# A change to a kernel

A Trainium2 kernel in raw Bass. Each change is traced through the code before it is run; then its result is given, and at the end why.

## The inputs

From the reference program:

~~~python
kernel_name = 'mk_metaformer_d1_conv_nchw256_59b277'
_drawn_inputs = setup_inputs
def setup_inputs(seed: int = 0):
    np.random.seed(seed)
    _w = jnp.asarray
    def _rec_inputs():
        import jax
        import jax.numpy as jnp
        _gk = jax.random.key(seed)
        x = -0.000929 + 1 * jax.random.normal(jax.random.fold_in(_gk, 1), (4, 256, 32, 32), jnp.float32)
        return x
    x = _rec_inputs()
    def _L0_conv_setup():
        import jax, jax.numpy as jnp
        import numpy as np
        RATE_NUM = 8
        MAX_RATE = 256
        C = 256
        key = jax.random.key(seed)
        k1, k2, k3, k4 = jax.random.split(key, 4)
        B, H, W = (4, 32, 32)
        x = jax.random.normal(k1, (B, MAX_RATE, H, W), dtype=jnp.float32)
        indexes = jax.random.randint(k2, (B * H * W,), 0, RATE_NUM, dtype=jnp.int64)
        std = np.sqrt(1.0 / 3.0) / np.sqrt(C)
        weight = jax.random.normal(k3, (RATE_NUM, MAX_RATE, C), dtype=jnp.float32) * std
        bound = 1.0 / np.sqrt(RATE_NUM)
        bias = jax.random.uniform(k4, (RATE_NUM, C), dtype=jnp.float32, minval=-bound, maxval=bound)
        return {'x': x, 'indexes': indexes, 'weight': weight, 'bias': bias}
    _L0_conv_all = _L0_conv_setup()
    _L0_conv_in = {k: v for k, v in _L0_conv_all.items() if k in ('indexes', 'weight', 'bias', )}
    del _L0_conv_all
    def _L0_ffn_setup():
        import jax, jax.numpy as jnp
        import numpy as np
        D_MODEL = 256
        N_EXPERTS = 16
        HIDDEN = 512
        SCALE = 0.02
        key = jax.random.key(seed)
        ks = jax.random.split(key, 5)
        x = jax.random.normal(ks[0], (4, 8192, D_MODEL), dtype=jnp.float32)
        gate_w = jax.random.normal(ks[1], (D_MODEL, N_EXPERTS), dtype=jnp.float32) * SCALE
        gate_b = jnp.zeros((N_EXPERTS,), dtype=jnp.float32)
        w1 = jax.random.normal(ks[2], (N_EXPERTS, D_MODEL, HIDDEN), dtype=jnp.float32) * SCALE
        w2 = jax.random.normal(ks[3], (N_EXPERTS, D_MODEL, HIDDEN), dtype=jnp.float32) * SCALE
        w3 = jax.random.normal(ks[4], (N_EXPERTS, HIDDEN, D_MODEL), dtype=jnp.float32) * SCALE
        return {'x': x, 'gate_w': gate_w, 'gate_b': gate_b, 'w1': w1, 'w2': w2, 'w3': w3}
    _L0_ffn_all = _L0_ffn_setup()
    _L0_ffn_in = {k: v for k, v in _L0_ffn_all.items() if k in ('gate_w', 'gate_b', 'w1', 'w2', 'w3', )}
    del _L0_ffn_all
    return {
        "x": x,
        "L0_conv_indexes": _L0_conv_in["indexes"],
        "L0_conv_weight": _L0_conv_in["weight"],
        "L0_conv_bias": _L0_conv_in["bias"],
        "L0_ffn_gate_w": _L0_ffn_in["gate_w"],
        "L0_ffn_gate_b": _L0_ffn_in["gate_b"],
        "L0_ffn_w1": _L0_ffn_in["w1"],
        "L0_ffn_w2": _L0_ffn_in["w2"],
        "L0_ffn_w3": _L0_ffn_in["w3"],
    }
def setup_inputs(seed=0):
    import zlib
    import numpy as np
    out = dict(_drawn_inputs(seed))
    spreads = {'L0_ffn_gate_b': (0.0, 0.8)}
    factors = {'L0_ffn_gate_w': 4.275, 'L0_ffn_w1': 3.938, 'L0_ffn_w2': 3.893, 'L0_ffn_w3': 3.893}
    for name, (base, spread) in spreads.items():
        noise = np.random.default_rng([zlib.crc32(name.encode()), seed]).standard_normal(out[name].shape)
        drawn = base * np.exp(spread * noise) if base else spread * noise
        out[name] = jnp.asarray(drawn.astype(out[name].dtype))
    for name, factor in factors.items():
        out[name] = (out[name] * factor).astype(out[name].dtype)
    return out
~~~

## The kernel

This version passes the check below. Parts that the changes do not touch are left out, as marked.

~~~python
from contextlib import ExitStack
import concourse.bass as bass
from concourse import mybir
F32 = mybir.dt.float32
I32 = mybir.dt.int32
U32 = mybir.dt.uint32
ALU = mybir.AluOpType
ACT = mybir.ActivationFunctionType
AX = mybir.AxisListType
P = 128
B, C, L = 4, 256, 1024
TOK = B * L
R = 8
E, HID = 16, 512
CC = C // P
HC = HID // P
TA = TOK // P
SB = (TOK - R) // P + R
SE = (2 * TOK - E) // P + E
CAP = TOK + P
ROW = C + 4
RING = 2
WE = 2 * CC * HID + HC * C
INVALID = 1.0e6
EPS_C, EPS_T = 1e-6, 1e-5
class Step:
    def __init__(self, n, h, p):
        self.n, self.h, self.p = n, h, p
def need(eng, sem, value):
    if isinstance(value, int) and value <= 0:
        return
    eng.wait_ge(sem, value)
def pipeline(eng, steps, unroll, lead, lag, body):
    def iteration(base, u):
        def at(k):
            d, p = divmod(u - k, unroll)
            if isinstance(base, int):
                n = base * unroll + u - k
                return Step(n, base + d, p) if 0 <= n < steps else None
            return Step(base * unroll + (u - k), base + d, p)
        body(at)
    first = -(-lag // unroll) + 1
    last = (steps - lead) // unroll
    for i in range(-lead, first * unroll):
        iteration(i // unroll, i % unroll)
    if last > first:
        with eng.Fori(first, last) as h:
            for u in range(unroll):
                iteration(h, u)
    for i in range(max(last, first) * unroll, steps + lag):
        iteration(i // unroll, i % unroll)
def metaformer_layer(nc, x, indexes, conv_w, conv_b, gate_w, gate_b, w1, w2, w3, out):
    with ExitStack() as ctx:
        def sb(name, shape, dt=F32):
            return ctx.enter_context(nc.sbuf_tensor(name, shape, dt))
        def psum(name, shape):
            return ctx.enter_context(nc.psum_tensor(name, shape, F32))
        def sem(name):
            return ctx.enter_context(nc.semaphore(name))
        def scratch(name, rows, cols):
            return nc.dram_tensor(name, (rows, cols), F32, kind="Internal").ap()
# ... lines 62 to 65 left out
        ident = sb("ident", [P, P])
        before = sb("before", [P, P])
        ones = sb("ones", [P, P])
# ... lines 69 to 76 left out
        eps_c = sb("eps_c", [P, 1])
        eps_t = sb("eps_t", [P, 1])
        cw = sb("cw", [P, CC, R, C])
        cb = sb("cb", [1, R, C])
        gw = sb("gw", [P, CC, E])
        gb = sb("gb", [P, E])
        ring = sb("ring", [P, RING, WE])
        idx_i = sb("idx_i", [TA, P], I32)
        idx_f = sb("idx_f", [TA, P])
        idx_t = sb("idx_t", [P, TA, 1])
# ... lines 87 to 106 left out
        c_cmp = sb("c_cmp", [P, SB, R])
        c_sel = sb("c_sel", [P, SB])
        c_sel_i = sb("c_sel_i", [P, SB], I32)
        x_in = sb("x_in", [P, 4, CC, P])
        a_row = sb("a_row", [P, 8, ROW])
        a_pi = sb("a_pi", [P, 8, 1], I32)
        a_st = sb("a_st", [P, 8, 6])
        a_mv = sb("a_mv", [P, 8, 2])
        a_sd = sb("a_sd", [P, 8, 1])
        b_row = sb("b_row", [P, 4, ROW])
# ... lines 117 to 140 left out
        e_t2 = sb("e_t2", [P, E], I32)
        e_tf = sb("e_tf", [P, E])
        e_inc = sb("e_inc", [P, E])
        e_inc_i = sb("e_inc_i", [P, E], I32)
        e_cmp = sb("e_cmp", [P, SE, E])
        e_cmt = sb("e_cmt", [P, SE, E])
        e_of = sb("e_of", [P, SE])
        e_clip = sb("e_clip", [P, SE])
        e_st = sb("e_st", [P, SE])
        e_j = sb("e_j", [P, SE])
        e_real = sb("e_real", [P, SE])
        e_j2 = sb("e_j2", [P, SE])
        e_adr = sb("e_adr", [P, SE])
        e_ad2 = sb("e_ad2", [P, SE])
        e_clip_i = sb("e_clip_i", [P, SE], I32)
        e_slot_i = sb("e_slot_i", [P, SE], I32)
        e_adr_i = sb("e_adr_i", [P, SE], I32)
        f_row = sb("f_row", [P, 4, ROW])
        f_k1 = sb("f_k1", [P, 4, 1])
        f_sg = sb("f_sg", [P, 4, 1])
        f_ds = sb("f_ds", [P, 4, 1])
        f_di = sb("f_di", [P, 4, 1], I32)
        f_th = sb("f_th", [P, 4, 1])
        f_g = sb("f_g", [P, 4, 1])
        f_xT = sb("f_xT", [P, 2, C])
        f_sil = sb("f_sil", [P, 2, HID])
        f_hid = sb("f_hid", [P, 2, HID])
        f_hT = sb("f_hT", [P, 2, HID])
        f_y = sb("f_y", [P, 4, C])
        t_tok = sb("t_tok", [P, TA, C])
        o_y1 = sb("o_y1", [P, 4, C])
        o_y2 = sb("o_y2", [P, 4, C])
        o_s = sb("o_s", [P, 4, C])
        o_r = sb("o_r", [P, 4, C])
        o_T = cw[:, 0].rearrange("p r n -> p (r n)").rearrange("p (b c t l) -> p b c t l", b=2, c=CC, t=4)
        ps_x = [psum(f"ps_x{i}", [P, 512]) for i in range(2)]
        ps_c = [psum(f"ps_c{i}", [P, 512]) for i in range(2)]
# ... lines 178 to 180 left out
        ps_h1, ps_h2, ps_hT = ps_t[0], ps_t[1], ps_g
# ... lines 182 to 184 left out
        cw_in, gw_in = sem("cw_in"), sem("gw_in")
# ... lines 186 to 205 left out
        totals, et = sem("totals"), sem("et")
        pads_known, table_known = sem("pads_known"), sem("table_known")
        pads_sent = sem("pads_sent")
        w_in = [sem(f"w_in{i}") for i in range(RING)]
        w_ready = sem("w_ready")
        f_in = [sem(f"f_in{i}") for i in range(4)]
        f_kd, f_sgd, f_dsd, f_did = sem("f_kd"), sem("f_sgd"), sem("f_dsd"), sem("f_did")
        f_thd, f_gd = sem("f_thd"), sem("f_gd")
        f_xtr, f_xcp, f_h1d, f_h2d = sem("f_xtr"), sem("f_xcp"), sem("f_h1d"), sem("f_h2d")
        f_sild, f_hidd, f_htr, f_hcp = sem("f_sild"), sem("f_hidd"), sem("f_htr"), sem("f_hcp")
        f_ymm, f_yd = sem("f_ymm"), sem("f_yd")
        f_sent = [sem(f"f_sent{i}") for i in range(4)]
        t_back = sem("t_back")
# ... lines 219 to 221 left out
        def value(eng, n):
            return n if isinstance(n, int) else nc.snap(n, engines=[eng.engine])
        def own_wait(eng):
            eng.wait_ge(consts, 1)
        x_v = x.rearrange("b (c p) h w -> b p c (h w)", p=P)
        out_v = out.rearrange("b (c p) h w -> b p c (h w)", p=P)
        w1_ring = ring[:, :, 0:CC * HID].rearrange("p s (c n) -> p s c n", c=CC)
        w2_ring = ring[:, :, CC * HID:2 * CC * HID].rearrange("p s (c n) -> p s c n", c=CC)
        w3_ring = ring[:, :, 2 * CC * HID:WE].rearrange("p s (c n) -> p s c n", c=HC)
        w1_v = w1.rearrange("e (c p) n -> e p c n", p=P)
        w2_v = w2.rearrange("e (c p) n -> e p c n", p=P)
        w3_v = w3.rearrange("e (c p) n -> e p c n", p=P)
        block = ctx.enter_context(nc.Block())
        @block.sync
        def _(sp):
            sp.dma_start(idx_i[:], indexes.rearrange("(t p) -> t p", p=P)).then_inc(idx_in, 16)
            def load_x(b, t, n, h):
                if not isinstance(n, int) or n >= 4:
                    need(sp, a_tr, n - 3)
                sp.dma_start(x_in[:, t % 4], x_v[b, :, :, t * P:(t + 1) * P]).then_inc(x_ready[t % 4], 16)
            for t in range(4):
                load_x(0, t, t, 0)
            for c in range(CC):
                sp.dma_start(cw[:, c], conv_w[:, c * P:(c + 1) * P, :].rearrange("r p n -> p r n")).then_inc(cw_in, 16)
            sp.dma_start(cb[:], conv_b.rearrange("(a r) n -> a r n", a=1)).then_inc(cw_in, 16)
            sp.dma_start(gw[:], gate_w.rearrange("(c p) e -> p c e", p=P)).then_inc(gw_in, 16)
            sp.dma_start(gb[:], gate_b.rearrange("(a e) -> a e", a=1).to_broadcast([P, E])).then_inc(gw_in, 16)
            sp.wait_ge(consts, 1)
# ... lines 250 to 258 left out
            with sp.Fori(1, B) as b:
                for t in range(8):
                    load_x(b, t, b * 8 + t, b * 2 + t // 4)
            def load_expert(e, slot):
                sp.dma_start(w1_ring[:, slot], w1_v[e]).then_inc(w_in[slot], 16)
                sp.dma_start(w2_ring[:, slot], w2_v[e]).then_inc(w_in[slot], 16)
                sp.dma_start(w3_ring[:, slot], w3_v[e]).then_inc(w_in[slot], 16)
            for e in range(RING):
                load_expert(e, e)
            for i in range(8):
                sp.wait_ge(a_sent[i], 16 * (TA // 8))
            def conv_rows_in(at):
                j = at(-3)
                if j:
                    need(sp, b_tsum, j.n - 3)
                    need(sp, b_took, j.n - 3)
                    sp.dma_start(b_row[:, j.p], conv_rows[bass.ds(j.n * P, P), :]).then_inc(b_in[j.p], 16)
                j = at(0)
                if j:
                    need(sp, b_tsum, j.n + 1)
                    sp.dma_start(t_rows[bass.ds(j.n * P, P), :], b_t[:, j.p]).then_inc(t_out[j.p], 16)
            pipeline(sp, SB, 4, 3, 0, conv_rows_in)
            for e in range(RING):
                sp.wait_ge(w_in[e], 48)
                sp.sem_inc(w_ready, 1)
            sp.wait_ge(table_known, 1)
            with sp.Fori(1, E // RING) as q:
                for u in range(RING):
                    last = sp.value_load(e_inc_i[0:1, bass.ds(q * RING + (u - RING), 1)], min_val=1, max_val=SE)
                    sp.wait_ge(f_ymm, last)
                    load_expert(bass.ds(q * RING + u, 1), u)
                    sp.wait_ge(w_in[u], q * 48 + 48)
                    sp.sem_inc(w_ready, 1)
            for i in range(4):
                sp.wait_ge(f_sent[i], 16 * ((SE + 3 - i) // 4))
            def y_in(at):
                j = at(-3)
                if j:
                    need(sp, o_rd, j.n - 3)
                    sp.dma_start(o_y1[:, j.p], y_rows[bass.ds(j.n * P, P), :]).then_inc(o_in[j.p], 16)
                    sp.dma_start(o_y2[:, j.p], y_rows[bass.ds(j.n * P + TOK, P), :]).then_inc(o_in[j.p], 16)
            pipeline(sp, TA, 4, 3, 0, y_in)
        @block.gpsimd
        def _(pool):
# ... lines 303 to 329 left out
            def scatter_conv(at):
                j = at(2)
                if j:
                    done = value(pool, j.n + 1)
                    own_wait(pool)
                    pool.wait_ge(a_copied, done)
                    pool.wait_ge(a_meta, done)
                    pool.indirect_dma_start(
                        out=conv_rows,
                        out_offset=bass.IndirectOffsetOnAxis(ap=a_pi[:, j.p], axis=0),
                        in_=a_row[:, j.p], in_offset=None).then_inc(a_sent[j.p], 16)
# ... lines 341 to 357 left out
            for e in range(E + 1):
                pool.indirect_dma_start(
                    out=ffn_rows, out_offset=bass.IndirectOffsetOnAxis(ap=e_pad[:, e:e + 1], axis=0),
                    in_=pad_row[:], in_offset=None).then_inc(pads_sent, 16)
            for i in range(4):
                pool.wait_ge(t_out[i], 16 * ((SB + 3 - i) // 4))
            def scatter_y(at):
                j = at(1)
                if j:
                    done = value(pool, j.n + 1)
                    own_wait(pool)
                    pool.wait_ge(f_did, done)
                    pool.wait_ge(f_yd, done)
                    pool.indirect_dma_start(
                        out=y_rows, out_offset=bass.IndirectOffsetOnAxis(ap=f_di[:, j.p], axis=0),
                        in_=f_y[:, j.p], in_offset=None, bounds_check=2 * TOK - 1,
                        oob_is_err=False).then_inc(f_sent[j.p], 16)
            for t in range(TA):
                pool.indirect_dma_start(
                    out=t_tok[:, t], out_offset=None, in_=t_rows,
                    in_offset=bass.IndirectOffsetOnAxis(ap=c_pos_i[:, t:t + 1], axis=0)).then_inc(t_back, 16)
            pipeline(pool, SE, 4, 0, 1, scatter_y)
        @block.tensor
        def _(pe):
            pe.wait_ge(consts, 18)
            pe.wait_ge(rt, 1)
            pe.transpose(ps_x[0][:, 0:TA], idx_f[:], ident[0:TA, 0:TA]).then_inc(idx_tr, 1)
            pe.wait_ge(rt, 3)
            hot = c_one[:].rearrange("p t r -> p (t r)")
            pe.matmul(ps_c[0][:, 0:TA * R], before[:], hot, start=True, stop=True)
            pe.matmul(ps_t[0][:, 0:TA * R], ones[:], hot, start=True, stop=True).then_inc(rank_c, 1)
            def transpose_x(at):
                j = at(0)
                if j:
                    pe.wait_ge(x_ready[j.p], j.h * 16 + 16)
                    need(pe, a_copied, j.n - 1)
                    for c in range(CC):
                        last = pe.transpose(ps_x[j.p % 2][:, c * P:(c + 1) * P],
                                            x_in[:, j.p, c], ident[:])
                    last.then_inc(a_tr, 1)
# ... lines 398 to 401 left out
            def conv_and_gate(at):
                j = at(0)
                if j:
                    r = pe.value_load(c_sel_i[0:1, bass.ds(j.n, 1)], min_val=0, max_val=R - 1)
                    acc = ps_c[j.p % 2][:, 0:C]
                    need(pe, b_tsum, j.n - 1)
                    pe.matmul(acc, ones[0:1, :], cb[:, bass.ds(r, 1), :].rearrange("p a n -> p (a n)"),
                              start=True, stop=False)
                    pe.wait_ge(b_xcp, j.n + 1)
                    for c in range(CC):
# ... lines 412 to 450 left out
            pe.matmul(ps_r[:, 0:E], ones[:], b_acc[:, (SB - 1) % 4], start=True,
                      stop=True).then_inc(totals, 1)
            pe.wait_ge(table_known, 1)
            pe.wait_ge(b_tsum, SB)
            def expert(at):
                j = at(-1)
                if j:
                    pe.wait_ge(f_in[j.p], j.h * 16 + 16)
                    need(pe, f_xcp, j.n - 1)
                    for c in range(CC):
                        last = pe.transpose(ps_x[j.p % 2][:, c * P:(c + 1) * P],
                                            f_row[:, j.p, c * P:(c + 1) * P], ident[:])
                    last.then_inc(f_xtr, 1)
                j = at(0)
                if j:
                    e = pe.value_load(e_clip_i[0:1, bass.ds(j.n, 1)], min_val=0, max_val=E - 1)
                    slot = pe.value_load(e_slot_i[0:1, bass.ds(j.n, 1)], min_val=0, max_val=RING - 1)
                    pe.wait_ge(w_ready, e + 1)
                    pe.wait_ge(f_xcp, j.n + 1)
                    need(pe, f_sild, j.n)
                    for c in range(CC):
                        last = pe.matmul(ps_h1[:], f_xT[:, j.p % 2, c * P:(c + 1) * P],
                                         w1_ring[:, bass.ds(slot, 1), c].rearrange("p a n -> p (a n)"),
                                         start=(c == 0), stop=(c == CC - 1))
                    last.then_inc(f_h1d, 1)
                i = at(1)
                if i:
                    pe.wait_ge(f_hidd, i.n + 1)
                    need(pe, f_hcp, i.n)
                    for c in range(HC):
                        last = pe.transpose(ps_hT[:, c * P:(c + 1) * P], f_hid[:, i.p % 2, c * P:(c + 1) * P], ident[:])
                    last.then_inc(f_htr, 1)
                if j:
                    need(pe, f_hidd, j.n)
                    for c in range(CC):
                        last = pe.matmul(ps_h2[:], f_xT[:, j.p % 2, c * P:(c + 1) * P],
                                         w2_ring[:, bass.ds(slot, 1), c].rearrange("p a n -> p (a n)"),
                                         start=(c == 0), stop=(c == CC - 1))
                    last.then_inc(f_h2d, 1)
                if i:
                    slot_i = pe.value_load(e_slot_i[0:1, bass.ds(i.n, 1)], min_val=0, max_val=RING - 1)
                    pe.wait_ge(f_hcp, i.n + 1)
                    need(pe, f_yd, i.n - 1)
                    for c in range(HC):
                        last = pe.matmul(ps_c[i.p % 2][:, 0:C], f_hT[:, i.p % 2, c * P:(c + 1) * P],
                                         w3_ring[:, bass.ds(slot_i, 1), c].rearrange("p a n -> p (a n)"),
                                         start=(c == 0), stop=(c == HC - 1))
                    last.then_inc(f_ymm, 1)
            pipeline(pe, SE, 4, 1, 1, expert)
            def transpose_out(at):
                j = at(0)
                if j:
                    pe.wait_ge(o_rd, j.n + 1)
                    need(pe, o_cp, j.n - 1)
                    for c in range(CC):
                        last = pe.transpose(ps_t[j.p % 2][:, c * P:(c + 1) * P],
                                            o_r[:, j.p, c * P:(c + 1) * P], ident[:])
                    last.then_inc(o_tr, 1)
            pipeline(pe, TA, 4, 0, 0, transpose_out)
        @block.scalar
        def _(act):
# ... lines 512 to 553 left out
                    need(act, b_rstd, j.n - 3)
                    nc.scalar.activation(b_sd[:, j.p], b_mv[:, j.p, 1:2], ACT.Sqrt, bias=eps_t[:]).then_inc(b_std, 1)
            pipeline(act, SB, 4, 1, 2, rows_b)
            act.wait_ge(table_known, 1)
            act.wait_ge(pads_sent, 16 * (E + 1))
            for i in range(4):
                act.wait_ge(b_sent[i], 32 * ((SB + 3 - i) // 4))
            def expert_act(at):
                j = at(-2)
                if j:
                    adr = act.value_load(e_adr_i[0:1, bass.ds(j.n, 1)], min_val=0, max_val=E * CAP)
                    need(act, f_xtr, j.n - 3)
                    need(act, f_did, j.n - 3)
                    need(act, f_thd, j.n - 3)
                    act.dma_start(f_row[:, j.p], ffn_rows[bass.ds(adr, P), :]).then_inc(f_in[j.p], 16)
                j = at(0)
                if j:
                    act.wait_ge(f_h1d, j.n + 1)
                    need(act, f_hidd, j.n - 1)
                    nc.scalar.activation(f_sil[:, j.p % 2], ps_h1[:], ACT.Silu).then_inc(f_sild, 1)
                    act.wait_ge(f_sgd, j.n + 1)
                    need(act, f_gd, j.n - 3)
                    nc.scalar.activation(f_th[:, j.p], f_row[:, j.p, C + 3:C + 4], ACT.Tanh,
                                         scale=f_sg[:, j.p]).then_inc(f_thd, 1)
                j = at(1)
                if j:
                    act.wait_ge(f_htr, j.n + 1)
                    need(act, f_ymm, j.n - 1)
                    nc.scalar.copy(f_hT[:, j.p % 2], ps_hT[:]).then_inc(f_hcp, 1)
            pipeline(act, SE, 4, 2, 1, expert_act)
            def out_tile(j, buf, group_before):
                act.wait_ge(o_tr, j.n + 1)
                if j.p == 0 and group_before is not None:
                    act.wait_ge(o_out[buf], group_before)
                nc.scalar.copy(o_T[:, buf, :, j.p],
                               ps_t[j.p % 2][:, 0:C].rearrange("p (c l) -> p c l", c=CC)
                               ).then_inc(o_cp, 1)
            def image(b):
                for buf in range(2):
                    for p in range(4):
                        h = b * 2 + buf
                        before_it = None if isinstance(b, int) and b == 0 else b * 16
                        out_tile(Step(h * 4 + p, h, p), buf, before_it)
                    act.wait_ge(o_cp, b * 8 + (4 * buf + 4))
                    act.dma_start(out_v[b, :, :, buf * 512:(buf + 1) * 512],
                                  o_T[:, buf].rearrange("p c t l -> p c (t l)")).then_inc(o_out[buf], 16)
# ... lines 600 to 605 left out
        def _(dve):
# ... lines 607 to 688 left out
            def rows_b(at):
# ... lines 690 to 758 left out
                if g:
                    dve.wait_ge(b_cn, g.n + 1)
                    need(dve, b_ac, g.n)
                    need(dve, b_rank, g.n - 2)
                    v.tensor_tensor(b_acc[:, g.p], b_acc[:, (g.p + 3) % 4], b_cnt[:, g.p], ALU.add).then_inc(b_ac, 1)
                if t:
                    need(dve, b_posi, t.n - 3)
                    v.tensor_copy(b_mt[:, t.p], b_row[:, t.p, C:C + 2]).then_inc(b_took, 1)
            pipeline(dve, SB, 4, 0, 3, rows_b)
            dve.wait_ge(totals, 1)
            v.tensor_copy(e_n[:, 0:E], ps_r[:, 0:E]).then_inc(et, 1)
            dve.wait_ge(et, 1)
            v.tensor_tensor(e_pad[:], e_n[:], pad_base[:], ALU.add).then_inc(pads_known, 1)
            v.tensor_scalar(e_ti[:], e_n[:, 0:E], float(P - 1), None, ALU.add).then_inc(et, 1)
            dve.wait_ge(et, 2)
            v.tensor_scalar(e_t2[:], e_ti[:], 7, None, ALU.arith_shift_right).then_inc(et, 1)
            dve.wait_ge(et, 3)
            v.tensor_scalar(e_tf[:], e_t2[:], 1.0, None, ALU.max).then_inc(et, 1)
            dve.wait_ge(et, 4)
            v.tensor_tensor_scan(e_inc[:], c_ones[:, 0:E], e_tf[:], 0.0, ALU.mult, ALU.add).then_inc(et, 1)
            dve.wait_ge(et, 5)
            v.tensor_copy(e_inc_i[:], e_inc[:]).then_inc(et, 1)
            v.tensor_tensor(e_cmp[:], e_inc[:].rearrange("p (a e) -> p a e", a=1).to_broadcast([P, SE, E]),
                            iota_s[:].rearrange("p (s a) -> p s a", a=1).to_broadcast([P, SE, E]),
                            ALU.is_le).then_inc(et, 1)
            dve.wait_ge(et, 7)
            v.tensor_reduce(e_of[:], e_cmp[:], AX.X, ALU.add).then_inc(et, 1)
            v.tensor_tensor(e_cmt[:], e_cmp[:], e_tf[:].rearrange("p (a e) -> p a e", a=1).to_broadcast([P, SE, E]),
                            ALU.mult).then_inc(et, 1)
# ... lines 788 to 794 left out
            v.tensor_tensor(e_j[:], iota_s[:], e_st[:], ALU.subtract).then_inc(et, 1)
            dve.wait_ge(et, 15)
            v.tensor_scalar(e_slot_i[:], e_clip_i[:], RING - 1, None, ALU.bitwise_and).then_inc(et, 1)
            v.tensor_tensor(e_j2[:], e_j[:], e_real[:], ALU.mult).then_inc(et, 1)
            dve.wait_ge(et, 17)
            v.scalar_tensor_tensor(out=e_adr_i[:], in0=e_j2[:], scalar=float(P), in1=e_adr[:], op0=ALU.mult,
                                   op1=ALU.add).then_inc(table_known, 1)
            def expert_dve(at):
                j = at(0)
                if j:
                    dve.wait_ge(f_in[j.p], j.h * 16 + 16)
                    need(dve, f_gd, j.n - 3)
                    v.tensor_scalar(f_k1[:, j.p], f_row[:, j.p, C + 1:C + 2], e_of[:, bass.ds(j.n, 1)], None,
                                       ALU.is_equal).then_inc(f_kd, 1)
                    dve.wait_ge(f_kd, j.n + 1)
                    v.tensor_scalar(f_sg[:, j.p], f_k1[:, j.p], 1.0, -0.5, ALU.mult, ALU.add).then_inc(f_sgd, 1)
                    v.tensor_scalar(f_ds[:, j.p], f_k1[:, j.p], -float(TOK), float(TOK), ALU.mult,
                                       ALU.add).then_inc(f_dsd, 1)
                    dve.wait_ge(f_dsd, j.n + 1)
                    if not (isinstance(j.n, int) and j.n < 4):
                        dve.wait_ge(f_sent[j.p], j.h * 16)
                    v.tensor_scalar(f_di[:, j.p], f_ds[:, j.p], f_row[:, j.p, C:C + 1], None,
                                       ALU.add).then_inc(f_did, 1)
                j = at(-1)
                if j:
                    dve.wait_ge(f_xtr, j.n + 1)
                    need(dve, f_h2d, j.n - 1)
                    v.tensor_copy(f_xT[:, j.p % 2], ps_x[j.p % 2][:, 0:C]).then_inc(f_xcp, 1)
                j = at(1)
                if j:
                    dve.wait_ge(f_thd, j.n + 1)
                    v.tensor_scalar(f_g[:, j.p], f_th[:, j.p], 0.5, 0.5, ALU.mult, ALU.add).then_inc(f_gd, 1)
                    dve.wait_ge(f_ymm, j.n + 1)
                    dve.wait_ge(f_gd, j.n + 1)
                    if not (isinstance(j.n, int) and j.n < 4):
                        dve.wait_ge(f_sent[j.p], j.h * 16)
                    v.tensor_scalar(f_y[:, j.p], ps_c[j.p % 2][:, 0:C], f_g[:, j.p], None,
                                    ALU.mult).then_inc(f_yd, 1)
                j = at(0)
                if j:
                    dve.wait_ge(f_sild, j.n + 1)
                    dve.wait_ge(f_h2d, j.n + 1)
                    need(dve, f_htr, j.n - 1)
                    v.tensor_tensor(f_hid[:, j.p % 2], f_sil[:, j.p % 2], ps_h2[:], ALU.mult).then_inc(f_hidd, 1)
            pipeline(dve, SE, 4, 1, 1, expert_dve)
            dve.wait_ge(t_back, 16 * TA)
            def add_out(at):
                j = at(0)
                if j:
                    dve.wait_ge(o_in[j.p], j.h * 32 + 32)
                    v.tensor_tensor(o_s[:, j.p], o_y1[:, j.p], o_y2[:, j.p], ALU.add).then_inc(o_sd, 1)
                    dve.wait_ge(o_sd, j.n + 1)
                    need(dve, o_tr, j.n - 3)
                    v.tensor_tensor(o_r[:, j.p], o_s[:, j.p],
                                    t_tok[:, bass.ds(j.n, 1)].rearrange("p a n -> p (a n)"),
                                    ALU.add).then_inc(o_rd, 1)
            pipeline(dve, TA, 4, 0, 0, add_out)
_INS = ["x", "L0_conv_indexes", "L0_conv_weight", "L0_conv_bias", "L0_ffn_gate_w", "L0_ffn_gate_b",
        "L0_ffn_w1", "L0_ffn_w2", "L0_ffn_w3"]
def kernel(**inputs):
# ... lines 855 to 860 left out
    for name in _INS:
        a = _np.ascontiguousarray(inputs[name])
        arrays[f"in_{name}_dram"] = a
        args.append(nc.dram_tensor(f"in_{name}_dram", a.shape, _mybir.dt.from_np(a.dtype), kind="ExternalInput").ap())
    shape = tuple(inputs["x"].shape)
    args.append(nc.dram_tensor("out_0_dram", shape, _mybir.dt.float32, kind="ExternalOutput").ap())
# ... lines 867 to 870 left out
~~~

## The check

Each version is built for the chip and then run in the instruction-level simulator with its race detector on. The run must end, and the outputs must be finite and agree with the reference within bounds. A version can fail by a data race, a semaphore race, a deadlock, NaN or inf, wrong values, a read of memory that it has not written, or a refusal by the build. The simulator fills memory that was never written with NaN and refuses most reads of bytes that still belong to an earlier tile.

## Change 1, to the kernel above

~~~diff
--- before.py
+++ after.py
@@ -2,6 +2,7 @@
 import concourse.bass as bass
 from concourse import mybir
 F32 = mybir.dt.float32
+R32 = mybir.dt.float32r
 I32 = mybir.dt.int32
 U32 = mybir.dt.uint32
 ALU = mybir.AluOpType
@@ -77,10 +78,12 @@
         eps_c = sb("eps_c", [P, 1])
         eps_t = sb("eps_t", [P, 1])
         cw = sb("cw", [P, CC, R, C])
-        cb = sb("cb", [1, R, C])
+        cb = sb("cb", [P, R, C])
         gw = sb("gw", [P, CC, E])
         gb = sb("gb", [P, E])
-        ring = sb("ring", [P, RING, WE])
+        raw = sb("raw", [P, WE])
+        ring_hi = sb("ring_hi", [P, RING, WE], R32)
+        ring_lo = sb("ring_lo", [P, RING, WE], R32)
         idx_i = sb("idx_i", [TA, P], I32)
         idx_f = sb("idx_f", [TA, P])
         idx_t = sb("idx_t", [P, TA, 1])
@@ -107,8 +110,10 @@
         c_cmp = sb("c_cmp", [P, SB, R])
         c_sel = sb("c_sel", [P, SB])
         c_sel_i = sb("c_sel_i", [P, SB], I32)
-        x_in = sb("x_in", [P, 4, CC, P])
-        a_row = sb("a_row", [P, 8, ROW])
+        t_tok = sb("t_tok", [P, TA, C])
+        t_flat = t_tok[:].rearrange("p t n -> p (t n)")
+        x_in = t_flat[:, 0:8 * C].rearrange("p (s c n) -> p s c n", s=8, c=CC)
+        a_row = t_flat[:, 8 * C:8 * C + 8 * ROW].rearrange("p (s n) -> p s n", s=8)
         a_pi = sb("a_pi", [P, 8, 1], I32)
         a_st = sb("a_st", [P, 8, 6])
         a_mv = sb("a_mv", [P, 8, 2])
@@ -141,7 +146,6 @@
         e_t2 = sb("e_t2", [P, E], I32)
         e_tf = sb("e_tf", [P, E])
         e_inc = sb("e_inc", [P, E])
-        e_inc_i = sb("e_inc_i", [P, E], I32)
         e_cmp = sb("e_cmp", [P, SE, E])
         e_cmt = sb("e_cmt", [P, SE, E])
         e_of = sb("e_of", [P, SE])
@@ -149,29 +153,33 @@
         e_st = sb("e_st", [P, SE])
         e_j = sb("e_j", [P, SE])
         e_real = sb("e_real", [P, SE])
+        e_new = sb("e_new", [P, SE])
+        e_nx = sb("e_nx", [P, SE])
+        e_nc = sb("e_nc", [P, SE])
+        e_nslot_i = sb("e_nslot_i", [P, SE], I32)
+        e_next_i = sb("e_next_i", [P, SE], I32)
         e_j2 = sb("e_j2", [P, SE])
         e_adr = sb("e_adr", [P, SE])
         e_ad2 = sb("e_ad2", [P, SE])
         e_clip_i = sb("e_clip_i", [P, SE], I32)
         e_slot_i = sb("e_slot_i", [P, SE], I32)
         e_adr_i = sb("e_adr_i", [P, SE], I32)
-        f_row = sb("f_row", [P, 4, ROW])
+        f_row = b_row
         f_k1 = sb("f_k1", [P, 4, 1])
         f_sg = sb("f_sg", [P, 4, 1])
         f_ds = sb("f_ds", [P, 4, 1])
         f_di = sb("f_di", [P, 4, 1], I32)
         f_th = sb("f_th", [P, 4, 1])
         f_g = sb("f_g", [P, 4, 1])
-        f_xT = sb("f_xT", [P, 2, C])
+        f_xhi = sb("f_xhi", [P, 2, C], R32)
+        f_xlo = sb("f_xlo", [P, 2, C], R32)
         f_sil = sb("f_sil", [P, 2, HID])
         f_hid = sb("f_hid", [P, 2, HID])
-        f_hT = sb("f_hT", [P, 2, HID])
+        f_hhi = sb("f_hhi", [P, 2, HID], R32)
+        f_hlo = sb("f_hlo", [P, 2, HID], R32)
         f_y = sb("f_y", [P, 4, C])
-        t_tok = sb("t_tok", [P, TA, C])
-        o_y1 = sb("o_y1", [P, 4, C])
-        o_y2 = sb("o_y2", [P, 4, C])
-        o_s = sb("o_s", [P, 4, C])
-        o_r = sb("o_r", [P, 4, C])
+        o_y1, o_y2 = cw[:, 1, 0:4], cw[:, 1, 4:8]
+        o_s, o_r = cb[:, 0:4], cb[:, 4:8]
         o_T = cw[:, 0].rearrange("p r n -> p (r n)").rearrange("p (b c t l) -> p b c t l", b=2, c=CC, t=4)
         ps_x = [psum(f"ps_x{i}", [P, 512]) for i in range(2)]
         ps_c = [psum(f"ps_c{i}", [P, 512]) for i in range(2)]
@@ -206,13 +214,14 @@
         totals, et = sem("totals"), sem("et")
         pads_known, table_known = sem("pads_known"), sem("table_known")
         pads_sent = sem("pads_sent")
-        w_in = [sem(f"w_in{i}") for i in range(RING)]
-        w_ready = sem("w_ready")
+        raw_in = [sem(f"raw_in{k}") for k in range(3)]
+        w_hi, w_lo = sem("w_hi"), sem("w_lo")
         f_in = [sem(f"f_in{i}") for i in range(4)]
         f_kd, f_sgd, f_dsd, f_did = sem("f_kd"), sem("f_sgd"), sem("f_dsd"), sem("f_did")
         f_thd, f_gd = sem("f_thd"), sem("f_gd")
-        f_xtr, f_xcp, f_h1d, f_h2d = sem("f_xtr"), sem("f_xcp"), sem("f_h1d"), sem("f_h2d")
-        f_sild, f_hidd, f_htr, f_hcp = sem("f_sild"), sem("f_hidd"), sem("f_htr"), sem("f_hcp")
+        f_xtr, f_xhid, f_xlod = sem("f_xtr"), sem("f_xhid"), sem("f_xlod")
+        f_h1d, f_h2d, f_sild, f_hidd = sem("f_h1d"), sem("f_h2d"), sem("f_sild"), sem("f_hidd")
+        f_htr, f_hhid, f_hlod = sem("f_htr"), sem("f_hhid"), sem("f_hlod")
         f_ymm, f_yd = sem("f_ymm"), sem("f_yd")
         f_sent = [sem(f"f_sent{i}") for i in range(4)]
         t_back = sem("t_back")
@@ -225,12 +234,24 @@
             eng.wait_ge(consts, 1)
         x_v = x.rearrange("b (c p) h w -> b p c (h w)", p=P)
         out_v = out.rearrange("b (c p) h w -> b p c (h w)", p=P)
-        w1_ring = ring[:, :, 0:CC * HID].rearrange("p s (c n) -> p s c n", c=CC)
-        w2_ring = ring[:, :, CC * HID:2 * CC * HID].rearrange("p s (c n) -> p s c n", c=CC)
-        w3_ring = ring[:, :, 2 * CC * HID:WE].rearrange("p s (c n) -> p s c n", c=HC)
-        w1_v = w1.rearrange("e (c p) n -> e p c n", p=P)
-        w2_v = w2.rearrange("e (c p) n -> e p c n", p=P)
-        w3_v = w3.rearrange("e (c p) n -> e p c n", p=P)
+        part = [(0, CC * HID), (CC * HID, 2 * CC * HID), (2 * CC * HID, WE)]
+        w_v = [w1.rearrange("e (c p) n -> e p c n", p=P), w2.rearrange("e (c p) n -> e p c n", p=P),
+               w3.rearrange("e (c p) n -> e p c n", p=P)]
+        def chunk(ring, slot, k, c):
+            width = C if k == 2 else HID
+            start = part[k][0] + c * width
+            return ring[:, bass.ds(slot, 1), start:start + width].rearrange("p a n -> p (a n)")
+        def products(pe, acc, hi, lo, slot, k, lo_stands):
+            chunks = HC if k == 2 else CC
+            for c in range(chunks):
+                x_hi = hi[:, c * P:(c + 1) * P]
+                pe.matmul(acc, x_hi, chunk(ring_hi, slot, k, c), start=(c == 0), stop=False)
+                pe.matmul(acc, x_hi, chunk(ring_lo, slot, k, c), start=False, stop=False)
+            pe.wait_ge(*lo_stands)
+            for c in range(chunks):
+                last = pe.matmul(acc, lo[:, c * P:(c + 1) * P], chunk(ring_hi, slot, k, c),
+                                 start=False, stop=(c == chunks - 1))
+            return last
         block = ctx.enter_context(nc.Block())
         @block.sync
         def _(sp):
@@ -243,7 +264,7 @@
                 load_x(0, t, t, 0)
             for c in range(CC):
                 sp.dma_start(cw[:, c], conv_w[:, c * P:(c + 1) * P, :].rearrange("r p n -> p r n")).then_inc(cw_in, 16)
-            sp.dma_start(cb[:], conv_b.rearrange("(a r) n -> a r n", a=1)).then_inc(cw_in, 16)
+            sp.dma_start(cb[0:1], conv_b.rearrange("(a r) n -> a r n", a=1)).then_inc(cw_in, 16)
             sp.dma_start(gw[:], gate_w.rearrange("(c p) e -> p c e", p=P)).then_inc(gw_in, 16)
             sp.dma_start(gb[:], gate_b.rearrange("(a e) -> a e", a=1).to_broadcast([P, E])).then_inc(gw_in, 16)
             sp.wait_ge(consts, 1)
@@ -259,12 +280,11 @@
             with sp.Fori(1, B) as b:
                 for t in range(8):
                     load_x(b, t, b * 8 + t, b * 2 + t // 4)
-            def load_expert(e, slot):
-                sp.dma_start(w1_ring[:, slot], w1_v[e]).then_inc(w_in[slot], 16)
-                sp.dma_start(w2_ring[:, slot], w2_v[e]).then_inc(w_in[slot], 16)
-                sp.dma_start(w3_ring[:, slot], w3_v[e]).then_inc(w_in[slot], 16)
-            for e in range(RING):
-                load_expert(e, e)
+            def load_expert(e):
+                for k, (lo, hi) in enumerate(part):
+                    sp.dma_start(raw[:, lo:hi].rearrange("p (c n) -> p c n", n=(C if k == 2 else HID)),
+                                 w_v[k][e]).then_inc(raw_in[k], 16)
+            load_expert(0)
             for i in range(8):
                 sp.wait_ge(a_sent[i], 16 * (TA // 8))
             def conv_rows_in(at):
@@ -278,17 +298,9 @@
                     need(sp, b_tsum, j.n + 1)
                     sp.dma_start(t_rows[bass.ds(j.n * P, P), :], b_t[:, j.p]).then_inc(t_out[j.p], 16)
             pipeline(sp, SB, 4, 3, 0, conv_rows_in)
-            for e in range(RING):
-                sp.wait_ge(w_in[e], 48)
-                sp.sem_inc(w_ready, 1)
-            sp.wait_ge(table_known, 1)
-            with sp.Fori(1, E // RING) as q:
-                for u in range(RING):
-                    last = sp.value_load(e_inc_i[0:1, bass.ds(q * RING + (u - RING), 1)], min_val=1, max_val=SE)
-                    sp.wait_ge(f_ymm, last)
-                    load_expert(bass.ds(q * RING + u, 1), u)
-                    sp.wait_ge(w_in[u], q * 48 + 48)
-                    sp.sem_inc(w_ready, 1)
+            with sp.Fori(1, E) as e:
+                sp.wait_ge(w_lo, 3 * e)
+                load_expert(e)
             for i in range(4):
                 sp.wait_ge(f_sent[i], 16 * ((SE + 3 - i) // 4))
             def y_in(at):
@@ -361,6 +373,27 @@
                     in_=pad_row[:], in_offset=None).then_inc(pads_sent, 16)
             for i in range(4):
                 pool.wait_ge(t_out[i], 16 * ((SB + 3 - i) // 4))
+            def split_lo(nxt, slot, k):
+                part_k = slice(*part[k])
+                done = value(pool, nxt * 3 + (k + 1))
+                own_wait(pool)
+                pool.wait_ge(w_hi, done)
+                pool.tensor_tensor(ring_lo[:, bass.ds(slot, 1), part_k].rearrange("p a n -> p (a n)"),
+                                   raw[:, part_k],
+                                   ring_hi[:, bass.ds(slot, 1), part_k].rearrange("p a n -> p (a n)").bitcast(F32),
+                                   ALU.subtract).then_inc(w_lo, 1)
+            def expert_pool(at):
+                j = at(0)
+                if j:
+                    nxt = pool.value_load(e_next_i[0:1, bass.ds(j.n, 1)], min_val=0, max_val=E - 1)
+                    slot = pool.value_load(e_nslot_i[0:1, bass.ds(j.n, 1)], min_val=0, max_val=RING - 1)
+                    with pool.If(nxt != 0):
+                        split_lo(nxt, slot, 0)
+                        split_lo(nxt, slot, 1)
+                scatter_y(at)
+                if j:
+                    with pool.If(nxt != 0):
+                        split_lo(nxt, slot, 2)
             def scatter_y(at):
                 j = at(1)
                 if j:
@@ -372,11 +405,12 @@
                         out=y_rows, out_offset=bass.IndirectOffsetOnAxis(ap=f_di[:, j.p], axis=0),
                         in_=f_y[:, j.p], in_offset=None, bounds_check=2 * TOK - 1,
                         oob_is_err=False).then_inc(f_sent[j.p], 16)
+            pool.wait_ge(table_known, 1)
             for t in range(TA):
                 pool.indirect_dma_start(
                     out=t_tok[:, t], out_offset=None, in_=t_rows,
                     in_offset=bass.IndirectOffsetOnAxis(ap=c_pos_i[:, t:t + 1], axis=0)).then_inc(t_back, 16)
-            pipeline(pool, SE, 4, 0, 1, scatter_y)
+            pipeline(pool, SE, 4, 0, 1, expert_pool)
         @block.tensor
         def _(pe):
             pe.wait_ge(consts, 18)
@@ -405,7 +439,7 @@
                     r = pe.value_load(c_sel_i[0:1, bass.ds(j.n, 1)], min_val=0, max_val=R - 1)
                     acc = ps_c[j.p % 2][:, 0:C]
                     need(pe, b_tsum, j.n - 1)
-                    pe.matmul(acc, ones[0:1, :], cb[:, bass.ds(r, 1), :].rearrange("p a n -> p (a n)"),
+                    pe.matmul(acc, ones[0:1, :], cb[0:1, bass.ds(r, 1), :].rearrange("p a n -> p (a n)"),
                               start=True, stop=False)
                     pe.wait_ge(b_xcp, j.n + 1)
                     for c in range(CC):
@@ -453,49 +487,43 @@
             pe.wait_ge(table_known, 1)
             pe.wait_ge(b_tsum, SB)
             def expert(at):
-                j = at(-1)
-                if j:
-                    pe.wait_ge(f_in[j.p], j.h * 16 + 16)
-                    need(pe, f_xcp, j.n - 1)
-                    for c in range(CC):
-                        last = pe.transpose(ps_x[j.p % 2][:, c * P:(c + 1) * P],
-                                            f_row[:, j.p, c * P:(c + 1) * P], ident[:])
-                    last.then_inc(f_xtr, 1)
                 j = at(0)
                 if j:
                     e = pe.value_load(e_clip_i[0:1, bass.ds(j.n, 1)], min_val=0, max_val=E - 1)
                     slot = pe.value_load(e_slot_i[0:1, bass.ds(j.n, 1)], min_val=0, max_val=RING - 1)
-                    pe.wait_ge(w_ready, e + 1)
-                    pe.wait_ge(f_xcp, j.n + 1)
+                    pe.wait_ge(w_lo, e * 3 + 1)
+                    pe.wait_ge(f_xhid, j.n + 1)
                     need(pe, f_sild, j.n)
-                    for c in range(CC):
-                        last = pe.matmul(ps_h1[:], f_xT[:, j.p % 2, c * P:(c + 1) * P],
-                                         w1_ring[:, bass.ds(slot, 1), c].rearrange("p a n -> p (a n)"),
-                                         start=(c == 0), stop=(c == CC - 1))
-                    last.then_inc(f_h1d, 1)
+                    products(pe, ps_h1[:], f_xhi[:, j.p % 2], f_xlo[:, j.p % 2], slot, 0,
+                             (f_xlod, j.n + 1)).then_inc(f_h1d, 1)
                 i = at(1)
                 if i:
                     pe.wait_ge(f_hidd, i.n + 1)
-                    need(pe, f_hcp, i.n)
+                    need(pe, f_hlod, i.n)
                     for c in range(HC):
                         last = pe.transpose(ps_hT[:, c * P:(c + 1) * P], f_hid[:, i.p % 2, c * P:(c + 1) * P], ident[:])
                     last.then_inc(f_htr, 1)
                 if j:
+                    pe.wait_ge(w_lo, e * 3 + 2)
                     need(pe, f_hidd, j.n)
+                    products(pe, ps_h2[:], f_xhi[:, j.p % 2], f_xlo[:, j.p % 2], slot, 1,
+                             (f_xlod, j.n + 1)).then_inc(f_h2d, 1)
+                k = at(-1)
+                if k:
+                    pe.wait_ge(f_in[k.p], k.h * 16 + 16)
+                    need(pe, f_xlod, k.n - 1)
                     for c in range(CC):
-                        last = pe.matmul(ps_h2[:], f_xT[:, j.p % 2, c * P:(c + 1) * P],
-                                         w2_ring[:, bass.ds(slot, 1), c].rearrange("p a n -> p (a n)"),
-                                         start=(c == 0), stop=(c == CC - 1))
-                    last.then_inc(f_h2d, 1)
+                        last = pe.transpose(ps_x[k.p % 2][:, c * P:(c + 1) * P],
+                                            f_row[:, k.p, c * P:(c + 1) * P], ident[:])
+                    last.then_inc(f_xtr, 1)
                 if i:
+                    e_i = pe.value_load(e_clip_i[0:1, bass.ds(i.n, 1)], min_val=0, max_val=E - 1)
                     slot_i = pe.value_load(e_slot_i[0:1, bass.ds(i.n, 1)], min_val=0, max_val=RING - 1)
-                    pe.wait_ge(f_hcp, i.n + 1)
+                    pe.wait_ge(w_lo, e_i * 3 + 3)
+                    pe.wait_ge(f_hhid, i.n + 1)
                     need(pe, f_yd, i.n - 1)
-                    for c in range(HC):
-                        last = pe.matmul(ps_c[i.p % 2][:, 0:C], f_hT[:, i.p % 2, c * P:(c + 1) * P],
-                                         w3_ring[:, bass.ds(slot_i, 1), c].rearrange("p a n -> p (a n)"),
-                                         start=(c == 0), stop=(c == HC - 1))
-                    last.then_inc(f_ymm, 1)
+                    products(pe, ps_c[i.p % 2][:, 0:C], f_hhi[:, i.p % 2], f_hlo[:, i.p % 2], slot_i, 2,
+                             (f_hlod, i.n + 1)).then_inc(f_ymm, 1)
             pipeline(pe, SE, 4, 1, 1, expert)
             def transpose_out(at):
                 j = at(0)
@@ -554,10 +582,19 @@
                     need(act, b_rstd, j.n - 3)
                     nc.scalar.activation(b_sd[:, j.p], b_mv[:, j.p, 1:2], ACT.Sqrt, bias=eps_t[:]).then_inc(b_std, 1)
             pipeline(act, SB, 4, 1, 2, rows_b)
+            for k in range(3):
+                act.wait_ge(raw_in[k], 16)
+                nc.scalar.copy(ring_hi[:, 0, slice(*part[k])], raw[:, slice(*part[k])]).then_inc(w_hi, 1)
             act.wait_ge(table_known, 1)
             act.wait_ge(pads_sent, 16 * (E + 1))
             for i in range(4):
                 act.wait_ge(b_sent[i], 32 * ((SB + 3 - i) // 4))
+            def split_hi(nxt, slot, k, arrived, used, step):
+                part_k = slice(*part[k])
+                act.wait_ge(raw_in[k], arrived)
+                need(act, used, step)
+                nc.scalar.copy(ring_hi[:, bass.ds(slot, 1), part_k].rearrange("p a n -> p (a n)"),
+                               raw[:, part_k]).then_inc(w_hi, 1)
             def expert_act(at):
                 j = at(-2)
                 if j:
@@ -566,20 +603,32 @@
                     need(act, f_did, j.n - 3)
                     need(act, f_thd, j.n - 3)
                     act.dma_start(f_row[:, j.p], ffn_rows[bass.ds(adr, P), :]).then_inc(f_in[j.p], 16)
-                j = at(0)
-                if j:
+                j = at(1)
+                if j:
+                    act.wait_ge(f_htr, j.n + 1)
+                    need(act, f_ymm, j.n - 1)
+                    nc.scalar.copy(f_hhi[:, j.p % 2], ps_hT[:]).then_inc(f_hhid, 1)
+                j = at(0)
+                if j:
+                    nxt = act.value_load(e_next_i[0:1, bass.ds(j.n, 1)], min_val=0, max_val=E - 1)
+                    slot = act.value_load(e_nslot_i[0:1, bass.ds(j.n, 1)], min_val=0, max_val=RING - 1)
                     act.wait_ge(f_h1d, j.n + 1)
                     need(act, f_hidd, j.n - 1)
                     nc.scalar.activation(f_sil[:, j.p % 2], ps_h1[:], ACT.Silu).then_inc(f_sild, 1)
+                i = at(-1)
+                if i:
+                    act.wait_ge(f_xtr, i.n + 1)
+                    need(act, f_h2d, i.n - 1)
+                    nc.scalar.copy(f_xhi[:, i.p % 2], ps_x[i.p % 2][:, 0:C]).then_inc(f_xhid, 1)
+                if j:
                     act.wait_ge(f_sgd, j.n + 1)
                     need(act, f_gd, j.n - 3)
                     nc.scalar.activation(f_th[:, j.p], f_row[:, j.p, C + 3:C + 4], ACT.Tanh,
                                          scale=f_sg[:, j.p]).then_inc(f_thd, 1)
-                j = at(1)
-                if j:
-                    act.wait_ge(f_htr, j.n + 1)
-                    need(act, f_ymm, j.n - 1)
-                    nc.scalar.copy(f_hT[:, j.p % 2], ps_hT[:]).then_inc(f_hcp, 1)
+                    with act.If(nxt != 0):
+                        split_hi(nxt, slot, 0, nxt * 16 + 16, f_h1d, j.n)
+                        split_hi(nxt, slot, 1, nxt * 16 + 16, f_h2d, j.n)
+                        split_hi(nxt, slot, 2, nxt * 16 + 16, f_ymm, j.n)
             pipeline(act, SE, 4, 2, 1, expert_act)
             def out_tile(j, buf, group_before):
                 act.wait_ge(o_tr, j.n + 1)
@@ -765,6 +814,10 @@
                     need(dve, b_posi, t.n - 3)
                     v.tensor_copy(b_mt[:, t.p], b_row[:, t.p, C:C + 2]).then_inc(b_took, 1)
             pipeline(dve, SB, 4, 0, 3, rows_b)
+            for k in range(3):
+                dve.wait_ge(w_hi, k + 1)
+                v.tensor_tensor(ring_lo[:, 0, slice(*part[k])], raw[:, slice(*part[k])],
+                                ring_hi[:, 0, slice(*part[k])].bitcast(F32), ALU.subtract).then_inc(w_lo, 1)
             dve.wait_ge(totals, 1)
             v.tensor_copy(e_n[:, 0:E], ps_r[:, 0:E]).then_inc(et, 1)
             dve.wait_ge(et, 1)
@@ -777,7 +830,7 @@
             dve.wait_ge(et, 4)
             v.tensor_tensor_scan(e_inc[:], c_ones[:, 0:E], e_tf[:], 0.0, ALU.mult, ALU.add).then_inc(et, 1)
             dve.wait_ge(et, 5)
-            v.tensor_copy(e_inc_i[:], e_inc[:]).then_inc(et, 1)
+            v.memset(e_new[:, 0:1], 1.0).then_inc(et, 1)
             v.tensor_tensor(e_cmp[:], e_inc[:].rearrange("p (a e) -> p a e", a=1).to_broadcast([P, SE, E]),
                             iota_s[:].rearrange("p (s a) -> p s a", a=1).to_broadcast([P, SE, E]),
                             ALU.is_le).then_inc(et, 1)
@@ -798,8 +851,23 @@
             v.tensor_tensor(e_j2[:], e_j[:], e_real[:], ALU.mult).then_inc(et, 1)
             dve.wait_ge(et, 17)
             v.scalar_tensor_tensor(out=e_adr_i[:], in0=e_j2[:], scalar=float(P), in1=e_adr[:], op0=ALU.mult,
-                                   op1=ALU.add).then_inc(table_known, 1)
+                                   op1=ALU.add)
+            v.tensor_scalar(e_nx[:], e_clip[:], 1.0, None, ALU.add).then_inc(et, 1)
+            v.tensor_tensor(e_new[:, 1:SE], e_clip[:, 1:SE], e_clip[:, 0:SE - 1], ALU.is_gt).then_inc(et, 1)
+            dve.wait_ge(et, 20)
+            v.scalar_tensor_tensor(out=e_nc[:], in0=e_nx[:], scalar=float(E), in1=e_new[:], op0=ALU.is_lt,
+                                   op1=ALU.mult).then_inc(et, 1)
+            dve.wait_ge(et, 21)
+            v.tensor_tensor(e_next_i[:], e_nc[:], e_nx[:], ALU.mult).then_inc(et, 1)
+            dve.wait_ge(et, 22)
+            v.tensor_scalar(e_nslot_i[:], e_next_i[:], RING - 1, None, ALU.bitwise_and).then_inc(table_known, 1)
             def expert_dve(at):
+                j = at(1)
+                if j:
+                    dve.wait_ge(f_hhid, j.n + 1)
+                    need(dve, f_ymm, j.n - 1)
+                    v.tensor_tensor(f_hlo[:, j.p % 2], ps_hT[:], f_hhi[:, j.p % 2].bitcast(F32),
+                                    ALU.subtract).then_inc(f_hlod, 1)
                 j = at(0)
                 if j:
                     dve.wait_ge(f_in[j.p], j.h * 16 + 16)
@@ -817,9 +885,16 @@
                                        ALU.add).then_inc(f_did, 1)
                 j = at(-1)
                 if j:
-                    dve.wait_ge(f_xtr, j.n + 1)
+                    dve.wait_ge(f_xhid, j.n + 1)
                     need(dve, f_h2d, j.n - 1)
-                    v.tensor_copy(f_xT[:, j.p % 2], ps_x[j.p % 2][:, 0:C]).then_inc(f_xcp, 1)
+                    v.tensor_tensor(f_xlo[:, j.p % 2], ps_x[j.p % 2][:, 0:C], f_xhi[:, j.p % 2].bitcast(F32),
+                                    ALU.subtract).then_inc(f_xlod, 1)
+                j = at(0)
+                if j:
+                    dve.wait_ge(f_sild, j.n + 1)
+                    dve.wait_ge(f_h2d, j.n + 1)
+                    need(dve, f_htr, j.n - 1)
+                    v.tensor_tensor(f_hid[:, j.p % 2], f_sil[:, j.p % 2], ps_h2[:], ALU.mult).then_inc(f_hidd, 1)
                 j = at(1)
                 if j:
                     dve.wait_ge(f_thd, j.n + 1)
@@ -830,12 +905,6 @@
                         dve.wait_ge(f_sent[j.p], j.h * 16)
                     v.tensor_scalar(f_y[:, j.p], ps_c[j.p % 2][:, 0:C], f_g[:, j.p], None,
                                     ALU.mult).then_inc(f_yd, 1)
-                j = at(0)
-                if j:
-                    dve.wait_ge(f_sild, j.n + 1)
-                    dve.wait_ge(f_h2d, j.n + 1)
-                    need(dve, f_htr, j.n - 1)
-                    v.tensor_tensor(f_hid[:, j.p % 2], f_sil[:, j.p % 2], ps_h2[:], ALU.mult).then_inc(f_hidd, 1)
             pipeline(dve, SE, 4, 1, 1, expert_dve)
             dve.wait_ge(t_back, 16 * TA)
             def add_out(at):
~~~

### Trace

1. The diff, in order.
 - `R32` is added. `cb` grows to `[P, R, C]`. `ring` becomes `raw`, `ring_hi` and `ring_lo`.
 - `x_in` and `a_row` become views of `t_tok`, which is declared earlier.
 - `e_inc_i` goes. `e_new`, `e_nx`, `e_nc`, `e_nslot_i` and `e_next_i` come. `f_row = b_row`.
 - `f_xT` and `f_hT` split into hi/lo pairs. `o_y1` and `o_y2` lie on `cw[:, 1]`; `o_s` and `o_r` lie on `cb`.
 - Semaphores: `w_in` and `w_ready` become `raw_in`, `w_hi` and `w_lo`; `f_xcp` and `f_hcp` split in two. Helpers `chunk` and `products` are added.
 - Sync: `load_expert` fills `raw`, and a loop waits on `w_lo`. The bias load names `cb[0:1]`.
 - Pool: `split_lo`, `expert_pool`, and a wait on `table_known` before the `t_tok` gathers.
 - Tensor: `expert` is reordered with three products per chunk. The conv bias reads `cb[0:1]`.
 - Scalar: the hi split of expert 0, `split_hi`, and reordered `expert_act`.
 - Vector: the lo split of expert 0; the table code's memset, five tail instructions and moved `table_known`; reordered `expert_dve`.

2. Space. `WE` = 2048 + 1024 = 3072 elements, 12288 bytes. The old ring is 24576 bytes; raw plus two rings is 12288 + 49152 = 61440, growth 36864. The hi/lo pairs add 2048 + 4096, and the five tables of `SE` = 63 + 16 = 79 add 1580. Removed: `x_in` 4096, `a_row` 8320, `f_row` 4160, four `o_` buffers 16384, `e_inc_i` 64. Net is about +11.6 KB. Since some declarations are left out, the total cannot be formed.

3. Does `t_tok` get overwritten while `x_in` or `a_row` live? The views end at 2048 + 2080 = 4128 of 8192 elements. The gathers now follow `pool.wait_ge(table_known, 1)`. That increment follows `totals`, which follows the conv rows, which sync loaded only after every `a_sent`. Thus every scatter read of `a_row` is over by then.

4. Is `b_row` still read when `f_row` is loaded? The scalar queue loads after `table_known`, and DVE emits that after its own `rows_b`. PE emits `totals` after its conv work. Other uses of `b_row` fall in unprinted lines, but all stand before `totals`.

5. Expert 0 weights. Sync loads `raw` in three parts (`raw_in[k]` = 16). Scalar copies to `ring_hi[:, 0]`, `w_hi` = 1, 2, 3. DVE waits `k + 1`, subtracts, `w_lo` = 1, 2, 3. Sync at e = 1 waits `w_lo >= 3`, so `raw` is free before the second load. Can DVE and Pool both meet a `w_lo` wait? Pool's first increment comes after `table_known`, which follows DVE's three on the DVE queue, so values 4 and up are Pool's alone.

6. Operand legality: Pool's `split_lo` reads `raw` and `ring_hi`, both SBUF, and writes SBUF. DVE's `f_xlo` takes one PSUM input and one SBUF input; the Trainium skill's PSUM page allows at most one tensor from PSUM per VectorE instruction, so this holds. Matmul operands are R32 on both sides.

7. The table code. First count `et` in DVE order: `e_n` 1; `e_ti` 2 (`e_pad` goes to `pads_known`); `e_t2` 3; `e_tf` 4; `e_inc` 5; the memset on `e_new[:, 0:1]` 6, in place of the removed `e_inc_i` copy; `e_cmp` 7; wait 7 fits. Then `e_of` 8, `e_cmt` 9.

8. Lines 788 to 794 are left out and lie between hunks whose offsets agree (777 to 830, 798 to 851: both 53), so the change leaves them alone. Then `e_j` increments and `dve.wait_ge(et, 15)` follows, guarding `e_j2`'s read of `e_j`. For that wait to cover `e_j` the count after it must be exactly 15: fewer would hang the earlier version, more would leave `e_j` uncovered. Next `e_slot_i` 16, `e_j2` 17, and `dve.wait_ge(et, 17)` agrees.

9. The tail. The `e_adr_i` instruction now ends `op1=ALU.add)` with no `then_inc` at all: it lost `table_known` and gained nothing. `e_nx` then gives `et` = 18, and `e_new[:, 1:SE]` gives 19. The next line is `dve.wait_ge(et, 20)`. Does anything else raise `et` to 20? Among printed lines only DVE increments `et`, and every later increment (`e_nc`, `e_next_i`) stands behind this wait on the same queue. The later waits, 21 after `e_nc` and 22 after `e_next_i`, count one ahead as well: with five increments after 17 they would fit, and the code has four. So the count tops out at 19 and the DVE stops here.

10. Could the hidden lines hold one extra increment? Then the count after `e_j` would be 16, and waits 15 and 17 would both be one short of their guarded producers (`e_j`, `e_j2`). Every printed wait of this chain, 1 to 5 and 7, equals the exact running count, so that reading is not supported.

11. Consequence. `table_known` comes only from `e_nslot_i`, four instructions past the stuck wait. PE stands at `pe.wait_ge(table_known, 1)`, scalar at its own, Pool before the `t_tok` gathers. Sync can load expert 1 once `w_lo` = 3, then waits for `w_lo >= 6`, which needs Pool's `split_lo`. No engine can free another.

12. Remaining places, briefly. For expert loops, at the first tile of expert e, `e_next_i` gives e + 1; scalar waits `raw_in` at `nxt * 16 + 16`, which matches one load per expert per part. For the last expert `e_nx` = 16 is not below 16, so `nxt` = 0 and the split is skipped. `split_hi` part 2 waits `f_ymm >= j.n`, covering the last tile of the slot's former expert. These would count correctly if reached.

13. Weighing. Aliasing, split counts and operand types close. The certain fault on every schedule is the DVE wait for `et >= 20` with only 19 increments ahead of it; it precedes every expert tile and needs no particular timing. A space refusal would come earlier, at build, but the net growth is modest and nothing printed forces it. The forecast is a hang.

Verdict before the run: it deadlocks (chance of passing: 3 in 100).

### Result

The version deadlocked.

~~~text
DeadlockException: Deadlock detected!
simulate(): machine quiescent with 14 timeline(s) still parked — deadlock:
  Core 0: DVE waits for an instruction of its own.
  The program has branches, so an instruction said to be still to come may never run.
  Core 0: DVE is stuck at I-8618 (TensorScalarPtr, kernel.py:858): et (Sem169) is 19 and must be >= 20. DVE I-8618 (TensorScalarPtr, kernel.py:858) would add 1, but DVE is stuck at it; 1 more instruction would add to it.
  Core 0: ACT is stuck at I-6018 (EventSemaphore, just before kernel.py:601): table_known (Sem171) is 0 a
~~~

## Trying a fix

Step 9 found this fault: DVE I-8618 at `kernel.py:858` is `e_nc`, with `et` at 19 against 20; the one more instruction is `e_next_i`. The ACT line is cut after `table_known` is 0. The repair must supply the missing increment on `e_adr_i`, which also covers that write.

~~~diff
--- before.py
+++ after.py
@@ -852,5 +852,5 @@
             dve.wait_ge(et, 17)
             v.scalar_tensor_tensor(out=e_adr_i[:], in0=e_j2[:], scalar=float(P), in1=e_adr[:], op0=ALU.mult,
-                                   op1=ALU.add)
+                                   op1=ALU.add).then_inc(et, 1)
             v.tensor_scalar(e_nx[:], e_clip[:], 1.0, None, ALU.add).then_inc(et, 1)
             v.tensor_tensor(e_new[:, 1:SE], e_clip[:, 1:SE], e_clip[:, 0:SE - 1], ALU.is_gt).then_inc(et, 1)
~~~

`e_adr_i`, `e_nx` and `e_new` now bring `et` to 18, 19 and 20, then `e_nc` gives 21 and `e_next_i` 22, so all three tail waits fit. `table_known` then also follows `e_adr_i`. No space is added. The risk is a second fault in the expert loops, the branches or the aliased buffers, which never ran before; their printed counts agree. Chance of passing: 84 in 100.

The patched version passed the check.

The run confirms that tail waits 20, 21 and 22 are reachable and that the expert loops and aliased buffers pass; the patched version was not run on a chip. It cures the fault and gives up nothing of the change. "The repair must supply the missing increment on `e_adr_i`" is too strong: waits of 19, 20 and 21 at the three tail places would also match the old increments. In that form no counted increment of `e_adr_i` would stand before `table_known`.

## Why change 1 failed

The deciding rule comes from the code and the message: a wait must be reachable from increments that do not stand behind it. Before the change `e_adr_i` raised `table_known` directly after `dve.wait_ge(et, 17)`, and no later wait on `et` followed on the DVE queue. The change took that increment away without putting one on `et`, yet the tail's waits of 20, 21 and 22 count `e_adr_i` as a step of the chain. A chip would hang as well; the Trainium skill's page on debugging hangs names unsatisfiable semaphore waits as a cause.

The trace in hindsight. Step 9 decided it. Step 8 ran the count past left-out lines by inferring that `e_j` leaves 15; the reported 19 settles that, and with it step 10. Step 11 is false in "four instructions past the stuck wait": `e_nslot_i` is the third compute instruction after it (`e_nc`, `e_next_i`, `e_nslot_i`), or the fifth item when the waits between are counted. The open space total of step 2 is settled for the build, since this version reached the simulator; the patched version leaves its declarations alone.

To carry over. When a chain of counted waits gains or loses instructions, recount every `then_inc` on that semaphore in queue order, and check that an instruction that does not raise the semaphore is not counted by the waits after it.
